# A change to a kernel

A Trainium2 kernel in raw Bass. Each change is traced through the code before it is run; then its result is given, and at the end why.

## The inputs

From the reference program:

~~~python
kernel_name = 'mk_conv_preact_d4_conv_nchw128_r4_c3ca42'
~~~

The reference program's inputs, by name, type and shape:

~~~text
x: float32 [4, 32, 16, 16]
L0_conv_w1: float32 [8, 32]
L0_conv_b1: float32 [8]
L0_conv_bn_gamma: float32 [8]
L0_conv_bn_beta: float32 [8]
L0_conv_bn_mean: float32 [8]
L0_conv_bn_var: float32 [8]
L0_conv_w2: float32 [49, 8]
L0_conv_b2: float32 [49]
L1_conv_conv1_w: float32 [32, 32, 3, 3]
L1_conv_conv1_b: float32 [32]
L1_conv_bn1_g: float32 [32]
L1_conv_bn1_b: float32 [32]
L1_conv_bn1_m: float32 [32]
L1_conv_bn1_v: float32 [32]
L1_conv_off_w: float32 [18, 32, 3, 3]
L1_conv_off_b: float32 [18]
L1_conv_dconv_w: float32 [32, 32, 3, 3]
L1_conv_dconv_b: float32 [32]
L1_conv_bn2_g: float32 [32]
L1_conv_bn2_b: float32 [32]
L1_conv_bn2_m: float32 [32]
L1_conv_bn2_v: float32 [32]
L2_conv_w_d: float32 [5, 32, 32, 1, 9]
L2_conv_w_u: float32 [5, 32, 32, 1, 9]
L2_conv_w_r: float32 [5, 32, 32, 9, 1]
L2_conv_w_l: float32 [5, 32, 32, 9, 1]
L3_conv_gn_weight: float32 [32]
L3_conv_gn_bias: float32 [32]
L3_conv_w1: float32 [64, 32]
L3_conv_b1: float32 [64]
L3_conv_w2: float32 [32, 64]
L3_conv_b2: float32 [32]
~~~

## The kernel

This version passes the check below. Parts that the changes do not touch are left out, as marked.

~~~python
from contextlib import ExitStack
import concourse.bass as bass
from concourse import mybir
F32 = mybir.dt.float32
BF16 = mybir.dt.bfloat16
ALU = mybir.AluOpType
ACT = mybir.ActivationFunctionType
AX = mybir.AxisListType
B, C, H, W = 4, 32, 16, 16
P = B * C
HW = H * W
Q = 32
RANK = 8
K7 = 7
FILTERS = RANK + 1
HALO7 = 8 + K7 - 1
ROWS7 = 11
UNITS7 = 5
HID_BANKS = (1, 2, 0, 1)
TAPS = 9
PAD = H + 2
OFFS = 2 * TAPS * B
NB = 3
STEPS = 20
LANE = 4 * H
DOTS = 4
ROUND = 12582912.0
KNN = 9
LINE = 96
LINES = 3
G = LINES * B
PARTS3 = 3 * KNN * B
SPAN = LINE * LINES
VAR, GAMMA, BIAS, MEAN, BETA = (NB * i for i in range(5))
W1R = 5 * NB
GN_W, GN_B, FFN_B2, FFN_B1, EPS, OFF_B = (W1R + RANK * B + i for i in range(6))
NPAR = OFF_B + OFFS
C_AVG, C_PAIR, C_NORM, C_DOTS = 0, P, 2 * P, 2 * P + B
C_BASE = C_DOTS + DOTS * DOTS * B
C_IOTA = C_BASE + 2 * OFFS
NCST = C_IOTA + 16
CB_EYE, CB_NEG, CB_COUNT, CB_TAP, CB_ONE = 0, LINE, 2 * LINE, 2 * LINE + KNN * B, 2 * LINE + KNN * (B + G)
NCB = CB_ONE + LINE
W_OFF, W_DEF = 0, TAPS * OFFS
NW1 = W_DEF + TAPS * P
WARM = (9, 23, 12, 14, 9, 4)
IMAGE_SHARE = {"vector": (0, 7), "scalar": (7, 11), "gpsimd": (11, 12)}
HAT_GROUPS = ((0, 1), (1, 3), (3, 6), (6, 9))
POOL_UNITS = {(0, 1), (1, 1), (5, 1), (7, 1)}
ABS_AT = (1, 3)
VECTOR_DRAINS = {19, 27, 33, 35}
SPREAD3 = ((3, 0), (7, 8), (4, 2), (5, 4), (6, 6))
DOTS_FIRST = 2
HALVES = (slice(0, P), slice(P, HW))
H_BANKS, Y_BANKS = ((0, 2), (4, 5)), (3, 6)
def pieces(step):
    r = H // 2 ** (5 - step % 5)
    if step // 5 % 2:
        r = (H - r) % H
    return [(r, 0, H - r)] + ([(0, H - r, r)] if r else [])
def updates(steps):
    return sum(len(pieces(n)) for n in range(steps))
def build(nc, x_d, par_d, ident_d, taps_d, wconv_d, wa_d, wb_d, wc_d, cst_d, sel_d, sel0_d, cb_d, out_d):
    with ExitStack() as ctx:
        def sb(name, shape, dt=F32):
            return ctx.enter_context(nc.sbuf_tensor(name, shape, dt))
        def sem(name):
            return ctx.enter_context(nc.semaphore(name))
        def view(ap, *dims):
            return bass.AP(ap.tensor, ap.offset, [list(ap.ap[0])] + [list(d) for d in dims])
        ps = ctx.enter_context(nc.psum_tensor("ps", [P, 8, 512], F32))
        par = sb("par", [P, NPAR])
        ident = sb("ident", [P, P])
        cst = sb("cst", [P, NCST])
        sel = sb("sel", [PARTS3, KNN * P], BF16)
# ... lines 76 to 80 left out
        wconv = sb("wconv", [3 * C, 3 * C])
        wband = sb("wband", [P, STEPS, 12, C])
        wc = sb("wc", [P, 4 * P])
        bnstd = sb("bnstd", [P, NB])
# ... lines 85 to 89 left out
        x1 = sb("x1", [P, HW])
        x2 = sb("x2", [P, HW])
        x3 = sb("x3", [P, HW])
        st6 = sb("st6", [P, 5, 6])
        mv = sb("mv", [P, 5, 2])
# ... lines 95 to 104 left out
        part0 = sb("part0", [P, 8, HW])
        g1x = sb("g1x", [3 * C, B, PAD * W])
        g1 = sb("g1", [P, HW])
        a1x = sb("a1x", [P, 3, PAD * W])
        base = sb("base", [P, 2, OFFS])
        base0 = sb("base0", [P, 2, 2 * B, 16])
        pos = sb("pos", [P, 2, OFFS])
        hats = sb("hats", [P, 2, TAPS, 2 * B, 16])
        mixed = sb("mixed", [P, 2, TAPS * P])
        st = sb("st", [P, 2, 2, B, HW])
        s = sb("s", [P, 2, 2, B, HW])
        r1 = sb("r1", [P, HW])
        g2 = sb("g2", [P, HW])
        yt = sb("yt", [P, B, LANE])
        ytb = sb("ytb", [P, B, LANE])
        t3 = sb("t3", [P, HW])
        g3p = sb("g3p", [P, PAD * PAD])
        avp = sb("avp", [P, PAD, PAD])
        maps = sb("maps", [P, 1 + DOTS, PAD * PAD])
        norms0 = sb("norms0", [B, SPAN + 2 * PAD + 2])
        dots0 = sb("dots0", [DOTS * B, SPAN + 2 * PAD + 2])
        lap = sb("lap", [P, 3, HW])
        df = sb("df", [P, 2, HW])
        mm = sb("mm", [P, 4])
        kn = sb("kn", [P, SPAN], BF16)
        nn = sb("nn", [LINE, KNN, G])
        nc_ = sb("nc_", [LINE, KNN, G])
        pr = sb("pr", [LINE, KNN, G])
        rec = sb("rec", [LINE, KNN, G])
        sim = sb("sim", [LINE, KNN, G])
        ex = sb("ex", [LINE, KNN, G])
# ... lines 136 to 161 left out
        prod0_ready, fold0_ready, sum0_ready = sem("prod0_ready"), sem("fold0_ready"), sem("sum0_ready")
        g1_ready, g1_laid = sem("g1_ready"), sem("g1_laid")
        conv_done, a1_ready = sem("conv_done"), sem("a1_ready")
        a1_left, a1_right, off_done = sem("a1_left"), sem("a1_right"), sem("off_done")
        base_ready = sem("base_ready")
        mixed_done, mixed_ready = sem("mixed_done"), sem("mixed_ready")
        pos_ready, own_dist_ready, dist_ready = sem("pos_ready"), sem("own_dist_ready"), sem("dist_ready")
        absd_ready, hats_ready = sem("absd_ready"), sem("hats_ready")
        prod_v, prod_g = sem("prod_v"), sem("prod_g")
        turned, drained_a, drained_v = sem("turned"), sem("drained_a"), sem("drained_v")
        sampled, r1_ready = sem("sampled"), sem("r1_ready")
        g2_ready = sem("g2_ready")
        y_laid = (sem("pair0_laid"), sem("pair1_laid"))
        z_done, band_doubled = sem("z_done"), sem("band_doubled")
        pair_updated = (sem("pair0_updated"), sem("pair1_updated"))
        t_laid = sem("t_laid")
        g3_ready, g3p_ready, sq_ready, map_v, map_g = (
            sem("g3_ready"), sem("g3p_ready"), sem("sq_ready"), sem("map_v"), sem("map_g"))
        avg_done, av_ready, lap_ready = sem("avg_done"), sem("av_ready"), sem("lap_ready")
        norms_done, norms0_ready, norms_turned = sem("norms_done"), sem("norms0_ready"), sem("norms_turned")
        dots_done, dots0_ready, dots_turned = sem("dots_done"), sem("dots0_ready"), sem("dots_turned")
        mm_ready, df_ready = sem("mm_ready"), sem("df_ready")
        nc_ready, pr_ready, rec_ready = sem("nc_ready"), sem("pr_ready"), sem("rec_ready")
        kn_ready, above_ready, rank_done = sem("kn_ready"), sem("above_ready"), sem("rank_done")
        nn_ready, sim_ready, ex_ready = sem("nn_ready"), sem("sim_ready"), sem("ex_ready")
        gn_in, gn_paired, gn_std = sem("gn_in"), sem("gn_paired"), sem("gn_std")
        gn_ready, gnout_ready = sem("gn_ready"), sem("gnout_ready")
        wparts_ready, wparts_turned = sem("wparts_ready"), sem("wparts_turned")
        wrows_ready, wb_done, p3_ready = sem("wrows_ready"), sem("wb_done"), sem("p3_ready")
        s3_ready, acc3_done = sem("s3_ready"), sem("acc3_done")
        enh_ready, h_done, h_a, h_v = sem("enh_ready"), sem("h_done"), sem("h_a"), sem("h_v")
        ffn_done, xe_ready, y_ready = sem("ffn_done"), sem("xe_ready"), sem("y_ready")
        def group_of(k):
            return next(c for c, (k0, k1) in enumerate(HAT_GROUPS) if k0 <= k < k1)
        def hat_group(c):
            k0, k1 = HAT_GROUPS[c]
            return view(hats[:, 0, k0, 0, 0:1], (TAPS * 8 * 16, 2), (16, 8 * (k1 - k0)), (1, 16))
        def distances(c):
            k0, k1 = HAT_GROUPS[c]
            return (view(pos[:, 0, 8 * k0:8 * k0 + 1], (OFFS, 2), (1, 8 * (k1 - k0)), (0, 16)),
                    view(cst[:, C_IOTA:C_IOTA + 1], (0, 2), (0, 8 * (k1 - k0)), (1, 16)))
        def flat_group(c):
            k0, k1 = HAT_GROUPS[c]
            return view(hats[:, 0, k0, 0, 0:1], (TAPS * 8 * 16, 2), (1, 128 * (k1 - k0)))
        def inner(padded):
            return padded[:, 1:1 + H, 1:1 + W]
        def rows(flat):
            return flat.rearrange("p (h w) -> p h w", w=W)
        g3v = g3p[:, :].rearrange("p (h w) -> p h w", w=PAD)
        def to_columns(b, j):
            return (view(g2[Q * b:Q * b + Q, j:j + 1], (4, 4), (W, H)),
                    view(yt[Q * j:Q * j + Q, b, 0:1], (H, 4), (1, H)))
        def to_rows(pair, j, i):
            return (view(yt[Q * j:Q * j + Q, 2 * pair, i:i + 1], (LANE, 2), (H, 4), (4, 4)),
                    view(ytb[Q * i:Q * i + Q, 2 * pair, j:j + 1], (LANE, 2), (4, 4), (W, 4)))
        def to_image(b, i):
            return (view(ytb[Q * i:Q * i + Q, b, 0:1], (W, 4), (1, W)),
                    view(t3[Q * b:Q * b + Q, W * i:W * i + 1], (4 * W, 4), (1, W)))
        def to_taps(b, dx):
            frm, to = max(dx - 1, 0), max(1 - dx, 0)
            n = W - abs(dx - 1)
            return (rows(g1[Q * b:Q * b + Q, :])[:, :, frm:frm + n],
                    rows(g1x[C * dx:C * dx + C, b, W:W + HW])[:, :, to:to + n])
        def images(engine):
            share = IMAGE_SHARE[engine]
            return [(n // 3, n % 3) for n in range(*share)]
        def moves(pair, engine):
            share = {"vector": (0, 4), "scalar": (4, 7), "gpsimd": (7, 8)}[engine]
            return [(2 * pair + n // 4, n % 4) for n in range(*share)]
        def turns(pair, engine):
            share = {"vector": (0, 9), "scalar": (9, 14), "gpsimd": (14, 16)}[engine]
            return [(pair, n // 4, n % 4) for n in range(*share)]
        block = ctx.enter_context(nc.Block())
        @block.sync
        def _(sp):
            sp.dma_start(x0[:, :], x_d).then_inc(x_loaded, 16)
            sp.dma_start(par[:, :], par_d).then_inc(par_loaded, 16)
            sp.dma_start(ident[:, :], ident_d).then_inc(ident_loaded, 16)
            sp.dma_start(taps7[:, 0:4, :, :], taps_d[:, 0:4, :, :]).then_inc(taps_loaded, 16)
            sp.dma_start(sel0[:, :], sel0_d).then_inc(sel0_loaded, 16)
            sp.dma_start(taps7[:, 4:FILTERS, :, :], taps_d[:, 4:FILTERS, :, :]).then_inc(late_taps_loaded, 16)
            sp.dma_start(cst[:, :], cst_d).then_inc(cst_loaded, 16)
            sp.dma_start(wconv[:, :], wconv_d).then_inc(wa_loaded, 16)
            sp.dma_start(wa[:, 0:W_DEF], wa_d[:, 0:W_DEF]).then_inc(wa_loaded, 16)
            sp.dma_start(wa[:, W_DEF:NW1], wa_d[:, W_DEF:NW1]).then_inc(wa_loaded, 16)
            sp.wait_ge(band_zeroed, 1)
            for a in range(4):
                sp.dma_start(wband[Q * a:Q * a + Q, :, a:a + TAPS, :], wb_d).then_inc(band_loaded, 16)
            sp.dma_start(wc[:, :], wc_d).then_inc(wc_loaded, 16)
            sp.dma_start(sel[:, :], sel_d).then_inc(wc_loaded, 16)
            sp.dma_start(cb[:, :], cb_d).then_inc(wc_loaded, 16)
            for n, pixels in enumerate(HALVES):
                sp.wait_ge(y_ready, n + 1)
                sp.dma_start(out_d[:, pixels], y[:, pixels]).then_inc(stored, 16)
            sp.wait_ge(stored, 32)
        @block.gpsimd
        def _(g):
            own = [0]
            def step(ins):
                own[0] += 1
                ins.then_inc(g_step, 1)
                g.wait_ge(g_step, own[0])
# ... lines 264 to 282 left out
            g.wait_ge(prod0_ready, 1)
            step(g.tensor_tensor(part0[:, 1, :], part0[:, 0, :], prod0[:, 0, 0, :], ALU.add))
            g.wait_ge(prod0_ready, 2)
            step(g.tensor_tensor(part0[:, 2, :], part0[:, 1, :], prod0[:, 1, 0, :], ALU.add))
            step(g.tensor_tensor(part0[:, 3, :], part0[:, 2, :], prod0[:, 1, 1, :], ALU.add))
            g.wait_ge(fold0_ready, 1)
            g.tensor_tensor(part0[:, 5, :], part0[:, 3, :], part0[:, 4, :], ALU.add).then_inc(sum0_ready, 1)
            g.wait_ge(borders_zeroed, 1)
            g.wait_ge(g1_ready, 1)
            for b, dx in images("gpsimd"):
                src, dst = to_taps(b, dx)
                g.tensor_copy(dst, src).then_inc(g1_laid, 1)
            g.wait_ge(g1_laid, 3 * B)
            g.wait_ge(cst_loaded, 16)
            g.wait_ge(par_loaded, 16)
            step(g.tensor_tensor(base[:, :, :], cst[:, C_BASE:C_BASE + 2 * OFFS].rearrange("p (a b) -> p a b", a=2),
                                 view(par[:, OFF_B:OFF_B + 1], (0, 2), (1, OFFS)), ALU.add))
            g.tensor_tensor(base0[:, :, :, :], view(base[:, 0, 0:1], (OFFS, 2), (1, 2 * B), (0, 16)),
                            view(cst[:, C_IOTA:C_IOTA + 1], (0, 2), (0, 2 * B), (1, 16)),
                            ALU.subtract).then_inc(base_ready, 1)
            g.wait_ge(pos_ready, 1)
            def distance(c):
                dist, grid = distances(c)
                g.tensor_tensor(hat_group(c), dist, grid, ALU.subtract).then_inc(dist_ready, 1)
            def multiply(k, half):
                g.wait_ge(hats_ready, group_of(k) + 1)
                if k >= 2:
                    g.wait_ge(turned, 4 * (k - 1))
                g.tensor_tensor(
                    st[:, k % 2, half, :, :].rearrange("p b (y x) -> p b y x", x=W),
                    view(hats[:, half, k, 0, 0:1], (16, B), (1, H), (0, W)),
                    view(hats[:, half, k, B, 0:1], (16, B), (0, H), (1, W)), ALU.mult).then_inc(prod_g, 1)
            distance(1)
            units = sorted(POOL_UNITS)
            multiply(*units[0])
            multiply(*units[1])
            distance(3)
            for k, half in units[2:]:
                multiply(k, half)
            g.wait_ge(g2_ready, 1)
            for pair in range(2):
                for b, j in moves(pair, "gpsimd"):
                    src, dst = to_columns(b, j)
                    g.tensor_copy(dst, src).then_inc(y_laid[pair], 1)
            for pair in range(2):
                g.wait_ge(pair_updated[pair], updates(STEPS // 2))
                for turn in turns(pair, "gpsimd"):
                    src, dst = to_rows(*turn)
                    g.tensor_copy(dst, src).then_inc(y_laid[pair], 1)
            for pair in range(2):
                g.wait_ge(pair_updated[pair], updates(STEPS))
                for b, i in moves(pair, "gpsimd"):
                    src, dst = to_image(b, i)
                    g.tensor_copy(dst, src).then_inc(t_laid, 1)
            g.wait_ge(g3_ready, 1)
            g.wait_ge(g3p_ready, 3)
            g.tensor_tensor(maps[:, 4, 0:305], g3p[:, 0:305], g3p[:, 19:324], ALU.mult).then_inc(map_g, 1)
            g.wait_ge(av_ready, 1)
            g.tensor_tensor(rows(lap[:, 1, :]), avp[:, 1:1 + H, 0:W], avp[:, 1:1 + H, 2:2 + W],
                            ALU.add).then_inc(lap_ready, 1)
            g.wait_ge(gn_ready, 1)
            g.tensor_scalar(rows(gnout[:, :]), g3v[:, 1:1 + H, 1:1 + W], gn[:, 3:4], par[:, GN_B:GN_B + 1],
                            ALU.mult, ALU.add).then_inc(gnout_ready, 1)
            g.wait_ge(df_ready, 1)
            step(g.tensor_scalar(df[:, 1, :], df[:, 0, :], 7.0, ROUND, ALU.mult, ALU.add))
            g.tensor_scalar(view(kn[:, 0:1], (PAD, H), (1, W)), rows(df[:, 1, :]), ROUND - 1.0, float(KNN),
                            ALU.subtract, ALU.min).then_inc(kn_ready, 1)
            g.wait_ge(gnout_ready, 1)
            g.wait_ge(p3_ready, 2)
            g.tensor_tensor(sum3[:, 0, :], prod3[:, 8, :], gnout[:, :], ALU.add).then_inc(s3_ready, 1)
            g.wait_ge(enh_ready, 2)
            g.tensor_tensor(xe[:, :], enh[:, :], x3[:, :], ALU.add).then_inc(xe_ready, 1)
        @block.scalar
        def _(a):
            def norm_std(n):
                a.wait_ge(var_ready, n + 1)
                a.activation(std[:, n:n + 1], mv[:, n, 1:2], ACT.Sqrt,
                             bias=par[:, EPS:EPS + 1]).then_inc(std_ready, 1)
# ... lines 361 to 372 left out
            for i in range(4):
                a.wait_ge(hid_done, i + 1)
                a.activation(hid[:, 2 * i:2 * i + 2, :].rearrange("p r n -> p (r n)"), ps[:, HID_BANKS[i], :],
                             ACT.Copy).then_inc(hid_ready, 1)
            norm_std(1)
            a.wait_ge(borders_zeroed, 1)
            a.wait_ge(g1_ready, 1)
            for b, dx in images("scalar"):
                src, dst = to_taps(b, dx)
                a.activation(dst, src, ACT.Copy).then_inc(g1_laid, 1)
            a.wait_ge(conv_done, 1)
            a.activation(a1x[:, 1, W:W + HW], ps[:, 0, 0:HW], ACT.Relu, bias=bnshift[:, 1:2],
                         scale=bnscale[:, 1:2]).then_inc(a1_ready, 1)
            a.wait_ge(a1_ready, 1)
            a.activation(rows(a1x[:, 2, W:W + HW])[:, :, 0:W - 1], rows(a1x[:, 1, W:W + HW])[:, :, 1:W],
                         ACT.Copy).then_inc(a1_left, 1)
            def mixed_out(n):
                a.wait_ge(mixed_done, n + 1)
                a.activation(mixed[:, n // 3, 384 * (n % 3):384 * (n % 3) + 384], ps[:, 1 + n, 0:384],
                             ACT.Copy).then_inc(mixed_ready, 1)
            def hat(c):
                a.wait_ge(absd_ready, c + 1)
                a.activation(flat_group(c), flat_group(c), ACT.Relu, bias=1.0).then_inc(hats_ready, 1)
# ... lines 396 to 402 left out
            for e in range(4 * TAPS):
# ... lines 404 to 409 left out
                k, kb, pair = e // 4, e // 2 % 2, e % 2
                a.wait_ge(turned, e + 1)
                if k >= 2:
                    a.wait_ge(sampled, 2 * (k - 2) + kb + 1)
                a.activation(s[:, k % 2, kb, 2 * pair:2 * pair + 2, :], ps[:, 1 + e % 6, :],
                             ACT.Copy).then_inc(drained_a, 1)
            a.wait_ge(sampled, 2 * TAPS)
            a.activation(r1[:, :], ps[:, 0, 0:HW], ACT.Relu, bias=bnshift[:, 2:3],
                         scale=bnscale[:, 2:3]).then_inc(r1_ready, 1)
            norm_std(2)
            a.wait_ge(g2_ready, 1)
            for pair in range(2):
                for b, j in moves(pair, "scalar"):
                    src, dst = to_columns(b, j)
                    a.activation(dst, src, ACT.Copy).then_inc(y_laid[pair], 1)
            for pair in range(2):
                a.wait_ge(pair_updated[pair], updates(STEPS // 2))
                for turn in turns(pair, "scalar"):
                    src, dst = to_rows(*turn)
                    a.activation(dst, src, ACT.Copy).then_inc(y_laid[pair], 1)
            for pair in range(2):
                a.wait_ge(pair_updated[pair], updates(STEPS))
                for b, i in moves(pair, "scalar"):
                    src, dst = to_image(b, i)
                    a.activation(dst, src, ACT.Copy).then_inc(t_laid, 1)
            norm_std(3)
            a.wait_ge(g3_ready, 1)
            a.wait_ge(g3p_ready, 3)
            a.activation(maps[:, 0, :], g3p[:, :], ACT.Square).then_inc(sq_ready, 1)
            a.wait_ge(avg_done, 1)
            a.activation(inner(avp), rows(ps[:, 0, 0:HW]), ACT.Copy).then_inc(av_ready, 1)
            a.wait_ge(norms_done, 1)
            a.activation(norms0[:, 0:PAD * PAD], ps[0:B, 7, 0:PAD * PAD], ACT.Copy).then_inc(norms0_ready, 1)
            a.wait_ge(gn_paired, 1)
            a.activation(gn[:, 1:2], ps[:, 5, 0:1], ACT.Sqrt, bias=par[:, EPS:EPS + 1]).then_inc(gn_std, 1)
            a.wait_ge(norms_turned, 1)
            a.activation(nn[:, :, :].rearrange("p k g -> p (k g)"), ps[0:LINE, 0, 0:KNN * G],
                         ACT.Sqrt).then_inc(nn_ready, 1)
            a.wait_ge(dots_done, 1)
            a.activation(dots0[:, 0:PAD * PAD], ps[0:DOTS * B, 1, 0:PAD * PAD], ACT.Copy).then_inc(dots0_ready, 1)
            a.wait_ge(sim_ready, 3)
            a.activation(ex[:, :, :], sim[:, :, :], ACT.Exp).then_inc(ex_ready, 1)
            a.wait_ge(wparts_turned, 1)
            a.activation(wrows[:, :], ps[0:PARTS3, 0, 0:SPAN], ACT.Copy).then_inc(wrows_ready, 1)
            for n, pixels in enumerate(HALVES):
                a.wait_ge(h_done, 2 * n + 1)
                a.activation(hff[:, 0, pixels], ps[:, H_BANKS[n][0], 0:P], ACT.Relu,
                             bias=par[:, FFN_B1:FFN_B1 + 1]).then_inc(h_a, 1)
        @block.vector
        def _(v):
            own = [0]
            def step(ins):
                own[0] += 1
                ins.then_inc(v_step, 1)
                v.wait_ge(v_step, own[0])
            def stats(n, image):
                step(v.bn_stats(st6[:, n, :], image))
                v.bn_aggr(mv[:, n, :], st6[:, n, :]).then_inc(var_ready, 1)
            def rstd_of(n):
                v.wait_ge(std_ready, n + 1)
                step(v.reciprocal(rstd[:, n:n + 1], std[:, n:n + 1]))
            def normed(n, out, image, signal):
                v.wait_ge(var_ready, n + 1)
                rstd_of(n)
                v.tensor_scalar(out, image, mv[:, n, 0:1], rstd[:, n:n + 1], ALU.subtract,
                                ALU.mult).then_inc(signal, 1)
# ... lines 476 to 484 left out
            step(v.tensor_tensor(bnrec[:, :], bnt[:, :], bnscale[:, :], ALU.mult))
            v.tensor_tensor(bnshift[:, :], bnrec[:, :], par[:, BETA:BETA + NB], ALU.add).then_inc(bn_ready, 1)
            v.wait_ge(g0_turned, 1)
            v.tensor_copy(g0t[:, :, :], ps[:, 2, 0:2 * P].rearrange("p (a b) -> p a b", a=2)).then_inc(g0t_ready, 1)
# ... lines 489 to 498 left out
            for i in range(1, UNITS7):
# ... lines 500 to 504 left out
                if i == 2:
                    v.wait_ge(prod0_ready, 3)
                    v.tensor_tensor(part0[:, 4, :], prod0[:, 2, 0, :], prod0[:, 2, 1, :],
                                    ALU.add).then_inc(fold0_ready, 1)
            v.wait_ge(prod0_ready, UNITS7 - 1)
            step(v.tensor_tensor(part0[:, 6, :], prod0[:, 3, 0, :], prod0[:, 3, 1, :], ALU.add))
# ... lines 511 to 518 left out
            for b, dx in images("vector"):
                src, dst = to_taps(b, dx)
                v.tensor_copy(dst, src).then_inc(g1_laid, 1)
            v.wait_ge(band_loaded, 64)
            for n in range(0, STEPS, 5):
# ... lines 524 to 531 left out
            v.tensor_tensor(hat_group(0), view(ps[:, 7, 0:1], (OFFS, 2), (1, 2 * B), (0, 16)),
                            base0[:, :, :, :], ALU.add).then_inc(own_dist_ready, 1)
            v.tensor_tensor(pos[:, :, :], ps[:, 7, 0:2 * OFFS].rearrange("p (a b) -> p a b", a=2),
                            base[:, :, :], ALU.add).then_inc(pos_ready, 1)
            def minus_abs(c):
                if c in (0, 2):
                    v.wait_ge(own_dist_ready, c // 2 + 1)
                else:
                    v.wait_ge(dist_ready, c // 2 + 1)
                v.scalar_tensor_tensor(out=flat_group(c), in0=flat_group(c), scalar=-1.0, in1=flat_group(c),
                                       op0=ALU.mult, op1=ALU.min).then_inc(absd_ready, 1)
            def drain(e):
                k, kb, pair = e // 4, e // 2 % 2, e % 2
                v.wait_ge(turned, e + 1)
                if k >= 2:
                    v.wait_ge(sampled, 2 * (k - 2) + kb + 1)
                v.tensor_copy(s[:, k % 2, kb, 2 * pair:2 * pair + 2, :],
                              ps[:, 1 + e % 6, :].rearrange("p (a b) -> p a b", a=2)).then_inc(drained_v, 1)
            minus_abs(0)
            minus_abs(1)
            for k in range(TAPS):
# ... lines 553 to 566 left out
                if k == ABS_AT[0] or k == ABS_AT[1]:
                    minus_abs(2 if k == ABS_AT[0] else 3)
                for e in sorted(VECTOR_DRAINS):
                    if e // 4 == k - 1:
# ... lines 571 to 574 left out
            v.wait_ge(r1_ready, 1)
            step(v.tensor_tensor(x2[:, :], x1[:, :], r1[:, :], ALU.add))
            stats(2, x2[:, :])
            normed(2, g2[:, :], x2[:, :], g2_ready)
            v.wait_ge(g2_ready, 1)
            for pair in range(2):
                for b, j in moves(pair, "vector"):
                    src, dst = to_columns(b, j)
                    v.tensor_copy(dst, src).then_inc(y_laid[pair], 1)
            for n in range(STEPS):
                tens = yt if n < STEPS // 2 else ytb
                for pair in range(2):
                    v.wait_ge(z_done, 2 * n + pair + 1)
                    for frm, to, count in pieces(n):
                        lanes = view(tens[:, 2 * pair, to:to + 1], (H, 8), (1, count))
                        v.scalar_tensor_tensor(out=lanes, in0=view(ps[:, pair, frm:frm + 1], (H, 8), (1, count)),
                                               scalar=0.0, in1=lanes, op0=ALU.max,
                                               op1=ALU.add).then_inc(pair_updated[pair], 1)
                    if n == STEPS // 2 - 1:
                        v.wait_ge(pair_updated[pair], updates(STEPS // 2))
                        for turn in turns(pair, "vector"):
                            src, dst = to_rows(*turn)
                            v.tensor_copy(dst, src).then_inc(y_laid[pair], 1)
                    if n == STEPS - 1:
                        v.wait_ge(pair_updated[pair], updates(STEPS))
                        for b, i in moves(pair, "vector"):
                            src, dst = to_image(b, i)
                            v.tensor_copy(dst, src).then_inc(t_laid, 1)
            v.wait_ge(t_laid, 16)
            step(v.tensor_tensor(x3[:, :], t3[:, :], x2[:, :], ALU.add))
            stats(3, x3[:, :])
            normed(3, g3v[:, 1:1 + H, 1:1 + W], rows(x3[:, :]), g3_ready)
            v.wait_ge(g3_ready, 1)
            v.tensor_copy(view(g3v[:, 0, 1:2], (17 * PAD, 2), (1, W)),
                          view(g3v[:, 2, 1:2], (13 * PAD, 2), (1, W))).then_inc(g3p_ready, 1)
            v.tensor_copy(view(g3v[:, 1, 0:1], (PAD, H), (17, 2)),
                          view(g3v[:, 1, 2:3], (PAD, H), (13, 2))).then_inc(g3p_ready, 1)
            v.tensor_copy(view(g3v[:, 0, 0:1], (17 * PAD, 2), (17, 2)),
                          view(g3v[:, 2, 2:3], (13 * PAD, 2), (13, 2))).then_inc(g3p_ready, 1)
            v.wait_ge(g3p_ready, 3)
            for m, off in ((1, 1), (2, PAD - 1), (3, PAD)):
                v.tensor_tensor(maps[:, m, 0:324 - off], g3p[:, 0:324 - off], g3p[:, off:324],
                                ALU.mult).then_inc(map_v, 1)
            v.tensor_scalar(gn[:, 0:1], mv[:, 3, 1:2], rstd[:, 3:4], rstd[:, 3:4], ALU.mult,
                            ALU.mult).then_inc(gn_in, 1)
            v.wait_ge(av_ready, 1)
            step(v.tensor_tensor(rows(lap[:, 0, :]), avp[:, 0:H, 1:1 + W], avp[:, 2:2 + H, 1:1 + W], ALU.add))
            step(v.scalar_tensor_tensor(out=rows(lap[:, 2, :]), in0=inner(avp), scalar=4.0,
                                        in1=rows(lap[:, 0, :]), op0=ALU.mult, op1=ALU.subtract))
# ... lines 624 to 632 left out
            v.wait_ge(mm_ready, 2)
            v.tensor_scalar(mm[:, 2:3], mm[:, 0:1], mm[:, 1:2], 1e-8, ALU.subtract, ALU.add).then_inc(mm_ready, 1)
            v.wait_ge(nn_ready, 1)
            v.tensor_scalar(nc_[:, :, :], nn[:, :, :], 1e-12, None, ALU.max).then_inc(nc_ready, 1)
# ... lines 637 to 668 left out
            def part(n):
                return view(wparts[:, 0, n, 0:1], (B, KNN), (PARTS3, LINES), (1, B))
# ... lines 671 to 695 left out
            for pixels in HALVES:
                v.tensor_tensor(enh[:, pixels], ps[:, 1, pixels], sum3[:, 2, pixels], ALU.add).then_inc(enh_ready, 1)
            for n, pixels in enumerate(HALVES):
                v.wait_ge(h_done, 2 * n + 2)
                v.tensor_scalar(hff[:, 1, pixels], ps[:, H_BANKS[n][1], 0:P], par[:, FFN_B1:FFN_B1 + 1], 0.0,
                                ALU.add, ALU.max).then_inc(h_v, 1)
            v.wait_ge(xe_ready, 1)
            for n, pixels in enumerate(HALVES):
                v.wait_ge(ffn_done, n + 1)
                v.scalar_tensor_tensor(out=y[:, pixels], in0=ps[:, Y_BANKS[n], 0:P], scalar=par[:, FFN_B2:FFN_B2 + 1],
                                       in1=xe[:, pixels], op0=ALU.add, op1=ALU.add).then_inc(y_ready, 1)
        @block.tensor
        def _(t):
            def keep_warm(count, bank):
                for _ in range(count):
                    t.matmul(ps[:, bank, :], zeros[:, 0:P], zeros[:, :], start=True, stop=True)
# ... lines 712 to 719 left out
            t.matmul(ps[0:Q, 0, 0:HW], par[:, W1R:W1R + RANK * B], g0[:, :], start=True,
                     stop=True).then_inc(f_done, 1)
            def filters(i):
                n = 2 if i < UNITS7 - 1 else 1
                out = ps[:, 3 + i, 0:n * HW].rearrange("p (r y x) -> p r y x", r=n, x=W)
                for half in range(2):
                    lo = 3 if half == 0 else 0
                    y0 = 0 if half == 0 else H - ROWS7
                    last = t.matmul(out[:, :, y0:y0 + ROWS7, :], g0t[:, half, :],
                                    taps7[:, 2 * i:2 * i + n, lo:lo + ROWS7, :],
                                    start=(half == 0), stop=(half == 1), skip_group_check=True)
                last.then_inc(filt_done, 1)
            def spread(i):
                if i == 3:
                    t.wait_ge(hid_ready, 1)
                for j in range(2):
                    r = 2 * i + j
                    last = t.matmul(ps[:, HID_BANKS[i], HW * j:HW * j + HW], sel0[:, P * r:P * r + P], fparts[:, :],
                                    start=True, stop=True)
                last.then_inc(hid_done, 1)
# ... lines 740 to 762 left out
            for dx in (1, 0, 2):
# ... lines 764 to 767 left out
                for dy in range(3):
                    col = W_OFF + OFFS * (3 * dy + dx)
                    for half in range(2):
                        at = (8 * half + dy) * W
                        for low in (0, 64):
                            last = t.matmul(ps[low:low + 64, 7, OFFS * half:OFFS * half + OFFS],
                                            a1x[:, dx, at + low:at + low + 64], wa[:, col:col + OFFS],
                                            start=(dx == 1 and dy == half == 0),
                                            stop=(dx == 2 and dy == 2), skip_group_check=True)
            last.then_inc(off_done, 1)
            def mix(n):
                half, c = n // 3, n % 3
                at = W + P * half
                t.matmul(ps[:, 1 + n, 0:384], a1x[:, 1, at:at + P],
                         wa[:, W_DEF + 384 * c:W_DEF + 384 * c + 384], start=True, stop=True).then_inc(mixed_done, 1)
            for n in range(6):
                mix(n)
            def drained(e):
                v_count = sum(d <= e for d in VECTOR_DRAINS)
                if e in VECTOR_DRAINS:
                    t.wait_ge(drained_v, v_count)
                else:
                    t.wait_ge(drained_a, e + 1 - v_count)
            def products_of(k, half):
                done = [(i, h) for i in range(k + 1) for h in range(2) if (i, h) <= (k, half)]
                pool = sum(u in POOL_UNITS for u in done)
                if (k, half) in POOL_UNITS:
                    t.wait_ge(prod_g, pool)
                else:
                    t.wait_ge(prod_v, len(done) - pool)
            def turn_hats(k, kb, pair, halves):
                e = 4 * k + 2 * kb + pair
                for i in range(2):
                    for half in halves:
                        last = t.transpose(ps[:, 1 + e % 6, HW * i + P * half:HW * i + P * half + P],
                                           st[:, k % 2, half, 2 * pair + i, P * kb:P * kb + P], ident[:, :])
                if 1 in halves:
                    last.then_inc(turned, 1)
            def sample(k):
                for kb in range(2):
                    for pair in range(2):
                        drained(4 * k + 2 * kb + pair)
                    for b in range(B):
                        col = TAPS * C * b + C * k
                        last = t.matmul(ps[Q * b:Q * b + Q, 0, 0:HW], mixed[:, kb, col:col + C],
                                        s[:, k % 2, kb, b, :], start=(k == 0 and kb == 0),
                                        stop=(k == TAPS - 1 and kb == 1))
                    last.then_inc(sampled, 1)
# ... lines 816 to 819 left out
                    for pair in range(2):
                        turn_hats(0, kb, pair, (half,))
            for k in range(1, TAPS):
                products_of(k, 0)
                products_of(k, 1)
                for kb in range(2):
                    for pair in range(2):
                        e = 4 * k + 2 * kb + pair
                        if e < 6:
                            t.wait_ge(mixed_ready, e + 1)
                        else:
                            drained(e - 6)
                        turn_hats(k, kb, pair, (0, 1))
                sample(k - 1)
            sample(TAPS - 1)
            t.wait_ge(r1_ready, 1)
            keep_warm(WARM[2], 7)
            t.wait_ge(band_doubled, STEPS // 5)
            for n in range(STEPS):
                tens = yt if n < STEPS // 2 else ytb
                for pair in range(2):
                    if n % (STEPS // 2) == 0:
                        t.wait_ge(y_laid[pair], 8 if n == 0 else 8 + 16)
                    else:
                        t.wait_ge(pair_updated[pair], updates(n))
                    for d in (0, -1, 1):
                        frm, to, count = max(d, 0), max(-d, 0), 4 - abs(d)
                        for low in (0, 64):
                            at = 4 * (1 - d) + low // Q
                            last = t.matmul(
                                ps[low:low + 64, pair, 0:2 * LANE].rearrange(
                                    "p (b n) -> p b n", b=2)[:, :, H * to:H * (to + count)],
                                wband[:, n, at:at + 2, :].rearrange("p a c -> p (a c)"),
                                tens[:, 2 * pair:2 * pair + 2, H * frm:H * (frm + count)],
                                start=(d == 0), stop=(d == 1), skip_group_check=True)
                    last.then_inc(z_done, 1)
            keep_warm(WARM[3], 7)
            t.wait_ge(g3_ready, 1)
            t.matmul(ps[:, 0, 0:HW], cst[:, C_AVG:C_AVG + P], g3v[:, 1:1 + H, 1:1 + W],
                     start=True, stop=True).then_inc(avg_done, 1)
            t.wait_ge(sq_ready, 1)
            t.matmul(ps[0:B, 7, 0:324], cst[:, C_NORM:C_NORM + B], maps[:, 0, :], start=True,
                     stop=True).then_inc(norms_done, 1)
            def dots(m):
                t.wait_ge(*((map_v, m + 1) if m < 3 else (map_g, 1)))
                off = (1, PAD - 1, PAD, PAD + 1)[m]
                return t.matmul(ps[0:DOTS * B, 1, 0:324 - off],
                                cst[:, C_DOTS + DOTS * B * m:C_DOTS + DOTS * B * (m + 1)],
                                maps[:, 1 + m, 0:324 - off], start=(m == 0), stop=(m == DOTS - 1),
                                skip_group_check=True)
            for m in range(DOTS_FIRST):
                dots(m)
            t.wait_ge(gn_in, 1)
            t.matmul(ps[:, 5, 0:1], cst[:, C_PAIR:C_PAIR + P], gn[:, 0:1], start=True,
                     stop=True).then_inc(gn_paired, 1)
            t.wait_ge(norms0_ready, 1)
            t.wait_ge(av_ready, 1)
            for k in range(KNN):
                for i in range(LINES):
                    at = LINE * i + k // 3 * PAD + k % 3
                    last = t.transpose(ps[0:LINE, 0, G * k + B * i:G * k + B * i + B], norms0[:, at:at + LINE],
                                       ident[0:B, 0:B])
            last.then_inc(norms_turned, 1)
            for m in range(DOTS_FIRST, DOTS):
# ... lines 884 to 886 left out
            t.matmul(ps[0:LINE, 6, 0:KNN * G], cb[0:1, CB_ONE:CB_ONE + LINE], cb[0:1, CB_TAP:CB_TAP + KNN * G],
                     start=True, stop=False, skip_group_check=True)
            t.wait_ge(dots0_ready, 1)
            for k in range(DOTS + 1):
                for i in range(LINES):
                    at = LINE * i + k // 3 * PAD + k % 3
                    last = t.transpose(ps[0:LINE, 2, 48 * k + 16 * i:48 * k + 16 * i + 16], dots0[:, at:at + LINE],
                                       ident[0:DOTS * B, 0:DOTS * B])
            last.then_inc(dots_turned, 1)
            keep_warm(WARM[5], 7)
            for o in range(1, KNN):
                if o == 5:
                    t.wait_ge(kn_ready, 1)
                    for i in range(LINES):
                        t.matmul(view(ps[0:LINE, 6, B * i:B * i + 1], (G, KNN), (1, B)),
                                 kn[:, LINE * i:LINE * i + LINE], cb[:, CB_COUNT:CB_COUNT + KNN * B],
                                 start=False, stop=False, skip_group_check=True)
                t.wait_ge(above_ready, o)
                n = (KNN - o) * G
                for out, sign in ((0, CB_EYE), (o * G, CB_NEG)):
                    last = t.matmul(ps[0:LINE, 6, out:out + n], cb[0:LINE, sign:sign + LINE],
                                    above[:, o - 1, 0:KNN - o, :].rearrange("p k g -> p (k g)"),
                                    start=False, stop=(o == KNN - 1), skip_group_check=True)
            last.then_inc(rank_done, 1)
            keep_warm(WARM[4], 7)
            t.wait_ge(sim_ready, 1)
            t.wait_ge(wparts_ready, 1)
# ... lines 914 to 929 left out
            for n, pixels in enumerate(HALVES):
                t.wait_ge(enh_ready, n + 1)
                for i in range(2):
                    t.matmul(ps[:, H_BANKS[n][i], 0:P], wc[:, P * i:P * i + P], enh[:, pixels], start=True,
                             stop=True).then_inc(h_done, 1)
            for n, pixels in enumerate(HALVES):
                for i, ready in ((0, h_a), (1, h_v)):
# ... lines 937 to 940 left out
def kernel(**inputs):
# ... lines 942 to 947 left out
    def per_channel(a):
        return np.tile(a, B)[:, None]
    def per_map(a):
        return np.concatenate([np.repeat(a, B), np.ones(P - RANK * B, f32)])[:, None]
# ... lines 952 to 961 left out
    ] + [w1.reshape(P, RANK * B), per_channel(f['L3_conv_gn_weight']),
         per_channel(f['L3_conv_gn_bias']), per_channel(f['L3_conv_b2']),
         np.tile(f['L3_conv_b1'], 2)[:, None],
         np.full((P, 1), 1e-5, f32), np.tile(off_b, (P, 1))], 1)
# ... lines 966 to 1019 left out
    args = [nc.dram_tensor(k, a.shape, F32 if a.dtype == f32 else BF16, kind="ExternalInput").ap()
            for k, a in arrays.items()]
    out = nc.dram_tensor("out", (P, HW), F32, kind="ExternalOutput").ap()
# ... lines 1023 to 1026 left out
~~~

## The check

Each version is built for the chip and then run in the instruction-level simulator with its race detector on. The run must end, and the outputs must be finite and agree with the reference within bounds. A version can fail by a data race, a semaphore race, a deadlock, NaN or inf, wrong values, a read of memory that it has not written, or a refusal by the build. The simulator fills memory that was never written with NaN and refuses most reads of bytes that still belong to an earlier tile.

## Change 1, to the kernel above

~~~diff
--- before.py
+++ after.py
@@ -52,6 +52,7 @@
 SPREAD3 = ((3, 0), (7, 8), (4, 2), (5, 4), (6, 6))
 DOTS_FIRST = 2
 HALVES = (slice(0, P), slice(P, HW))
+MOVE_BANK = 2
 H_BANKS, Y_BANKS = ((0, 2), (4, 5)), (3, 6)
 def pieces(step):
     r = H // 2 ** (5 - step % 5)
@@ -117,7 +118,6 @@
         g2 = sb("g2", [P, HW])
         yt = sb("yt", [P, B, LANE])
         ytb = sb("ytb", [P, B, LANE])
-        t3 = sb("t3", [P, HW])
         g3p = sb("g3p", [P, PAD * PAD])
         avp = sb("avp", [P, PAD, PAD])
         maps = sb("maps", [P, 1 + DOTS, PAD * PAD])
@@ -174,7 +174,7 @@
         y_laid = (sem("pair0_laid"), sem("pair1_laid"))
         z_done, band_doubled = sem("z_done"), sem("band_doubled")
         pair_updated = (sem("pair0_updated"), sem("pair1_updated"))
-        t_laid = sem("t_laid")
+        rows_turned, image_turned = sem("rows_turned"), sem("image_turned")
         g3_ready, g3p_ready, sq_ready, map_v, map_g = (
             sem("g3_ready"), sem("g3p_ready"), sem("sq_ready"), sem("map_v"), sem("map_g"))
         avg_done, av_ready, lap_ready = sem("avg_done"), sem("av_ready"), sem("lap_ready")
@@ -211,12 +211,6 @@
         def to_columns(b, j):
             return (view(g2[Q * b:Q * b + Q, j:j + 1], (4, 4), (W, H)),
                     view(yt[Q * j:Q * j + Q, b, 0:1], (H, 4), (1, H)))
-        def to_rows(pair, j, i):
-            return (view(yt[Q * j:Q * j + Q, 2 * pair, i:i + 1], (LANE, 2), (H, 4), (4, 4)),
-                    view(ytb[Q * i:Q * i + Q, 2 * pair, j:j + 1], (LANE, 2), (4, 4), (W, 4)))
-        def to_image(b, i):
-            return (view(ytb[Q * i:Q * i + Q, b, 0:1], (W, 4), (1, W)),
-                    view(t3[Q * b:Q * b + Q, W * i:W * i + 1], (4 * W, 4), (1, W)))
         def to_taps(b, dx):
             frm, to = max(dx - 1, 0), max(1 - dx, 0)
             n = W - abs(dx - 1)
@@ -228,9 +222,6 @@
         def moves(pair, engine):
             share = {"vector": (0, 4), "scalar": (4, 7), "gpsimd": (7, 8)}[engine]
             return [(2 * pair + n // 4, n % 4) for n in range(*share)]
-        def turns(pair, engine):
-            share = {"vector": (0, 9), "scalar": (9, 14), "gpsimd": (14, 16)}[engine]
-            return [(pair, n // 4, n % 4) for n in range(*share)]
         block = ctx.enter_context(nc.Block())
         @block.sync
         def _(sp):
@@ -324,16 +315,6 @@
                 for b, j in moves(pair, "gpsimd"):
                     src, dst = to_columns(b, j)
                     g.tensor_copy(dst, src).then_inc(y_laid[pair], 1)
-            for pair in range(2):
-                g.wait_ge(pair_updated[pair], updates(STEPS // 2))
-                for turn in turns(pair, "gpsimd"):
-                    src, dst = to_rows(*turn)
-                    g.tensor_copy(dst, src).then_inc(y_laid[pair], 1)
-            for pair in range(2):
-                g.wait_ge(pair_updated[pair], updates(STEPS))
-                for b, i in moves(pair, "gpsimd"):
-                    src, dst = to_image(b, i)
-                    g.tensor_copy(dst, src).then_inc(t_laid, 1)
             g.wait_ge(g3_ready, 1)
             g.wait_ge(g3p_ready, 3)
             g.tensor_tensor(maps[:, 4, 0:305], g3p[:, 0:305], g3p[:, 19:324], ALU.mult).then_inc(map_g, 1)
@@ -422,16 +403,6 @@
                 for b, j in moves(pair, "scalar"):
                     src, dst = to_columns(b, j)
                     a.activation(dst, src, ACT.Copy).then_inc(y_laid[pair], 1)
-            for pair in range(2):
-                a.wait_ge(pair_updated[pair], updates(STEPS // 2))
-                for turn in turns(pair, "scalar"):
-                    src, dst = to_rows(*turn)
-                    a.activation(dst, src, ACT.Copy).then_inc(y_laid[pair], 1)
-            for pair in range(2):
-                a.wait_ge(pair_updated[pair], updates(STEPS))
-                for b, i in moves(pair, "scalar"):
-                    src, dst = to_image(b, i)
-                    a.activation(dst, src, ACT.Copy).then_inc(t_laid, 1)
             norm_std(3)
             a.wait_ge(g3_ready, 1)
             a.wait_ge(g3p_ready, 3)
@@ -590,18 +561,16 @@
                         v.scalar_tensor_tensor(out=lanes, in0=view(ps[:, pair, frm:frm + 1], (H, 8), (1, count)),
                                                scalar=0.0, in1=lanes, op0=ALU.max,
                                                op1=ALU.add).then_inc(pair_updated[pair], 1)
-                    if n == STEPS // 2 - 1:
-                        v.wait_ge(pair_updated[pair], updates(STEPS // 2))
-                        for turn in turns(pair, "vector"):
-                            src, dst = to_rows(*turn)
-                            v.tensor_copy(dst, src).then_inc(y_laid[pair], 1)
-                    if n == STEPS - 1:
-                        v.wait_ge(pair_updated[pair], updates(STEPS))
-                        for b, i in moves(pair, "vector"):
-                            src, dst = to_image(b, i)
-                            v.tensor_copy(dst, src).then_inc(t_laid, 1)
-            v.wait_ge(t_laid, 16)
-            step(v.tensor_tensor(x3[:, :], t3[:, :], x2[:, :], ALU.add))
+                if n == STEPS // 2 - 1:
+                    for pair in range(2):
+                        v.wait_ge(rows_turned, pair + 1)
+                        v.tensor_copy(ytb[:, 2 * pair:2 * pair + 2, :].rearrange("p b (n j) -> p (b n) j", j=4),
+                                      view(ps[:, MOVE_BANK, Q * pair:Q * pair + 1], (1, Q), (512, 4))
+                                      ).then_inc(y_laid[pair], 1)
+            v.wait_ge(image_turned, 2)
+            step(v.tensor_tensor(x3[:, :].rearrange("p (g i w) -> p g i w", i=4, w=W),
+                                 view(ps[:, MOVE_BANK, 0:1], (W, 4), (512, 4), (1, W)),
+                                 x2[:, :].rearrange("p (g i w) -> p g i w", i=4, w=W), ALU.add))
             stats(3, x3[:, :])
             normed(3, g3v[:, 1:1 + H, 1:1 + W], rows(x3[:, :]), g3_ready)
             v.wait_ge(g3_ready, 1)
@@ -832,14 +801,34 @@
                         turn_hats(k, kb, pair, (0, 1))
                 sample(k - 1)
             sample(TAPS - 1)
+            def turn_rows(pair):
+                t.wait_ge(pair_updated[pair], updates(STEPS // 2))
+                for n in range(16):
+                    j, i = n % 4, (n + n // 4) % 4
+                    last = t.matmul(ps[Q * i:Q * i + Q, MOVE_BANK + j, Q * pair:Q * pair + Q],
+                                    ident[Q * j:Q * j + Q, Q * j:Q * j + Q],
+                                    view(yt[Q * j:Q * j + Q, 2 * pair, i:i + 1], (LANE, 2), (4, 4), (H, 4)),
+                                    start=True, stop=True)
+                last.then_inc(rows_turned, 1)
+            def turn_image(pair):
+                t.wait_ge(pair_updated[pair], updates(STEPS))
+                for n in range(8):
+                    i, b = n % 4, 2 * pair + (n + n // 4) % 2
+                    last = t.matmul(ps[Q * b:Q * b + Q, MOVE_BANK + i, 0:LANE],
+                                    ident[Q * i:Q * i + Q, Q * i:Q * i + Q], ytb[Q * i:Q * i + Q, b, :],
+                                    start=True, stop=True)
+                last.then_inc(image_turned, 1)
             t.wait_ge(r1_ready, 1)
             keep_warm(WARM[2], 7)
             t.wait_ge(band_doubled, STEPS // 5)
             for n in range(STEPS):
                 tens = yt if n < STEPS // 2 else ytb
+                if n == STEPS // 2:
+                    for pair in range(2):
+                        turn_rows(pair)
                 for pair in range(2):
                     if n % (STEPS // 2) == 0:
-                        t.wait_ge(y_laid[pair], 8 if n == 0 else 8 + 16)
+                        t.wait_ge(y_laid[pair], 8 if n == 0 else 8 + 1)
                     else:
                         t.wait_ge(pair_updated[pair], updates(n))
                     for d in (0, -1, 1):
@@ -853,6 +842,8 @@
                                 tens[:, 2 * pair:2 * pair + 2, H * frm:H * (frm + count)],
                                 start=(d == 0), stop=(d == 1), skip_group_check=True)
                     last.then_inc(z_done, 1)
+            for pair in range(2):
+                turn_image(pair)
             keep_warm(WARM[3], 7)
             t.wait_ge(g3_ready, 1)
             t.matmul(ps[:, 0, 0:HW], cst[:, C_AVG:C_AVG + P], g3v[:, 1:1 + H, 1:1 + W],
~~~

### Trace

1. The diff, hunk by hunk.
   - Adds `MOVE_BANK = 2`; the uses below touch PSUM banks 2 to 5.
   - Drops the SBUF tensor `t3`.
   - Replaces the semaphore `t_laid` with `rows_turned` and `image_turned`.
   - Drops `to_rows`, `to_image` and `turns`.
   - GpSimd and ScalarE lose their middle turns (`yt` to `ytb`) and final moves (`ytb` to `t3`), with the waits on `pair_updated`.
   - VectorE, after both pairs of step 9, waits on `rows_turned` and copies banks 2..5 to `ytb`, incrementing `y_laid[pair]`. After step 19 it waits for `image_turned` 2 and adds banks 2..5 to `x2`, giving `x3`.
   - TensorE gains `turn_rows` (16 matmuls per pair) and `turn_image` (8 per pair). Its step-10 wait becomes `8 + 1`.
   - TensorE calls `turn_image` for both pairs after step 19.

2. Do the rows land in the right place? The old code took `yt` quadrant j, element 64b + 16u + 4v + i, to `ytb` quadrant i, element 64b + 16v + 4u + j. The new moving operand has dims (64,2),(4,4),(16,4), so it streams b, v, u into PSUM column 32·pair + 16b + 4v + u of bank 2+j, partitions 32i. The copy's destination `p (b n) j` is 64b + 4n + j with n = 4v + u, hence 64b + 16v + 4u + j. The source view (1,32),(512,4) walks the same n, then the bank j. The merge of b and n is regular, since 16·4 = 64. For b=1, v=2, u=3, j=1: old 64+32+12+1 = 109, new 64+4·11+1 = 109. This matches.

3. Are all 16 (j, i) pairs covered? n=0..3 gives (0,0),(1,1),(2,2),(3,3); n=4..7 gives (0,1),(1,2),(2,3),(3,0); n=15 gives j=3, i=18%4=2. Each pair appears once. The stationary operand is the diagonal 32×32 identity block, with both operands starting at partition 32j, and the output at 32i. These are legal tile positions.

4. Can two row tiles write one bank at once? The Trainium skill (PSUM page) says TensorE writes from different row tiles of one tiling mode into one bank × quadrant collide. In `turn_rows` the row tile is j and the bank is 2+j. In `turn_image` the row tile is i and the bank is 2+i. Each bank therefore sees one row tile across both helpers, and this closes. `start=True` for pair 1 clears bits, not pair 0's data, and nothing accumulates there.

5. The image move: n=0..7 gives (i,b) = (0,0),(1,1),(2,0),(3,1),(0,1),(1,0),(2,1),(3,0) plus 2·pair, all eight. Old destination: `t3` element 64g + 16i + w. New: bank 2+i, column 16g + w, read through (16,4),(512,4),(1,16) against `x2` and `x3` as `(g i w)`. Same order. One PSUM input plus one SBUF input is legal on VectorE, and reading several banks in one instruction is allowed. The output is in SBUF.

6. Counts. `y_laid[pair]` receives 4+3+1 = 8 from the column moves, then one from the new copy, so 9 matches the wait. `rows_turned` reaches 2 and `image_turned` reaches 2, both incremented by TensorE alone. VectorE issues all step-9 updates before it waits for `rows_turned`; TensorE needs only those updates to proceed. No cycle appears.

7. Data hazards on `yt` and `ytb`. `turn_rows(pair)` waits for `updates(10)` on its pair, so `yt` is final. The two copies write all 128 partitions and all 64 elements of four lanes of `ytb`. VectorE's step-10 update reads `ytb` only after `z_done` 21, which follows `y_laid[0]` 9, so its own earlier write is complete. Closed.

8. Earlier users of banks 2..5: the last drains there precede the last matmuls of `sample(8)`, and TensorE passes `r1_ready` before reaching the steps. `turn_image` comes after `y_laid` 9 for both pairs, so both row copies have finished reading. `x3` is read-side safe because VectorE waits for `image_turned` 2, with no later TensorE write to these banks before `g3_ready`, which follows that addition. `keep_warm(WARM[3], 7)` uses bank 7. Closed.

9. Can `turn_rows(1)` overlap the pair-0 copy? TensorE runs `for pair in range(2): turn_rows(pair)` with no wait between them except `t.wait_ge(pair_updated[1], updates(10))`. VectorE runs:
   - step-9 update of pair 0;
   - step-9 update of pair 1, which brings `pair_updated[1]` to its target;
   - `v.wait_ge(rows_turned, 1)`, then a copy reading banks 2..5, columns 0..31, all partitions.

   After the pair-1 update, TensorE is released to write banks 2..5, columns 32..63, all quadrants. VectorE is released to read the same banks once `turn_rows(0)` ends. The copy for pair 0 waits for `rows_turned` 1, not 2; TensorE does not wait for `y_laid[0]` before `turn_rows(1)`, since that wait comes only afterwards in step 10.

10. Do disjoint columns save it? The bytes differ: 0..31 read, 32..63 written. The PSUM page puts the collision at bank × 32-partition quadrant whatever the address: a TensorE write and a VectorE read at disjoint columns raise `PSUM_COLLISION`, and colliding reads return wrong data. All four banks and all four quadrants are shared here.

11. Is overlap likely in time? `turn_rows(0)` needs only pair 0's update and follows TensorE's pair-1 step-9 matmuls, so it can run during VectorE's pair-1 update. That update's completion then releases `turn_rows(1)` just as VectorE goes on to its copy. If `turn_rows(0)` ends later, its last matmul's increment releases the copy while TensorE goes straight into the pair-1 matmuls. Either way the two streams meet, and no semaphore chain separates them.

12. Other neighbours. After the pair-0 copy, the pair-1 copy waits for `rows_turned` 2; TensorE then writes only banks 0 and 1. ScalarE and GpSimd, with the blocks removed, next wait on `var_ready` in `norm_std(3)` and on `g3_ready`; both come from VectorE after `x3`. The kernel is partly left out, so any hidden use of `t3` or `t_laid` cannot be checked.

13. Weighing. Layout, counts, coverage, row-tile banks and the final image read all hold. The one fault is the unordered pair of TensorE writes for pair 1 and VectorE's read for pair 0 in banks 2..5. It is a bank conflict with no byte overlap, so a detector working only on bytes would miss it, which is the main doubt. The forecast is a PSUM bank conflict at the middle turn.

Verdict before the run: it fails with a data race (chance of passing: 17 in 100).

### Result

The version failed with a data race.

~~~text
PsumBankConflict: PSUM bank conflict (core 0): PE WRITE(ps) and the earlier DVE READ(ps) both use PSUM bank 2, partitions 0-31, and nothing orders them: the earlier instruction is DVE instruction #116 and engine PE is only synchronized with DVE instructions through #115.
Prior Instruction I-545 : DVE TensorCopy wait:S[rows_turned]>=1 out=[dt.float32@ytb_set:[[256, 128], [1, 128]]] in=[dt.float32@ps_set+1024:[[4096, 128], [1, 32], [512, 4]]]  update:S[pair0_laid]++1
Current Instruction I-1310 :  PE Matmult wait:S[pair1_updated]>=18 out=[dt.float32@ps_set+1056:[[4096, 32], [1, 32]]] in=[dt.float32@yt_set+128:[[256, 32], [64, 2], [4, 4], [16, 4]], dt.float32@ident_set:[[128, 32], [1, 32]]] start_tensor_calc=True stop_tensor_calc=True tile_size=(32, 32) tile_position=(0, 0) 
~~~

## Trying a fix

Step 9 found it: DVE's `TensorCopy`, with `rows_turned>=1`, is the pair-0 read, and PE's `Matmult`, released by `pair1_updated>=18`, is the first of `turn_rows(1)`, in bank 2, partitions 0-31. Both copies must wait for both turns, since `y_laid` already orders later writes.

~~~diff
--- before.py
+++ after.py
@@ -564,5 +564,5 @@
                 if n == STEPS // 2 - 1:
                     for pair in range(2):
-                        v.wait_ge(rows_turned, pair + 1)
+                        v.wait_ge(rows_turned, 2)
                         v.tensor_copy(ytb[:, 2 * pair:2 * pair + 2, :].rearrange("p b (n j) -> p (b n) j", j=4),
                                       view(ps[:, MOVE_BANK, Q * pair:Q * pair + 1], (1, Q), (512, 4))
~~~

With `rows_turned` at 2 all 32 turning matmuls have finished before either copy reads banks 2 to 5. The next writes there, in `turn_image`, follow both `y_laid` waits of 9. No deadlock arises: `turn_rows(1)` needs only step-9 updates, issued before the wait. The remaining risk is a value shift, because identity matmuls now carry data that feeds later rounding, or a conflict in left-out lines. Both look small. Chance of passing: 88 in 100.

The patched version passed the check.

The run confirms that one wait, `v.wait_ge(rows_turned, 2)`, closes the conflict; the patched version was not run on a chip. It cures the fault and keeps the change. It gives up the overlap of the pair-0 copy with `turn_rows(1)`. The try's "Both copies must wait for both turns" is too strong: the pair-1 copy already waited for 2, and a TensorE wait for `y_laid[0]` at 9 before `turn_rows(1)` would also order them.

## Why change 1 failed

The rule that decides the case is the PSUM page's: a TensorE write and a VectorE read conflict by bank × 32-partition quadrant, so disjoint columns do not separate them.

Before the change the middle turn copied `yt` to `ytb`, both in SBUF, and touched no PSUM bank.

A chip would be harmed where the two accesses overlap: the same page gives `PSUM_COLLISION` and wrong read data.

The trace in hindsight. The forecast was right, and by the real cause. Steps 9 and 10 decided it, and both hold: the one sets the two waits side by side, the other supplies the rule. Recounted: `updates(10)` is 9 + 9 = 18, `y_laid` reaches 4 + 3 + 1 + 1 = 9, and the step-2 sample element is 109 both ways. The result settles step 13's doubt about a detector working only on bytes: it reports disjoint columns. Step 11's "Either way the two streams meet" is a timing guess that the run does not test; the missing order alone is established. Step 12 left hidden uses of `t3` and `t_laid` open; the patched version passed without either name defined. No second fault showed.

To carry over. When copies between engines become matmuls through PSUM in two halves, check whether the producer's second half is ordered against the consumer's read of the first, either before it or after it. If it is not, order the two, or give the halves different banks (or quadrants), since different columns of one bank do not separate them.
